# A change to a kernel

A Trainium2 kernel in raw Bass. Each change is traced through the code before it is run; then its result is given, and at the end why.

## The inputs

The reference program's inputs, by name, type and shape:

~~~text
x: float32 [3125, 32]
src: int32 [100000]
dst: int32 [100000]
edge_attr_4: float32 [100000, 4]
L0_gnn_W1: float32 [64, 64]
L0_gnn_b1: float32 [64]
L0_gnn_W2: float32 [64, 128]
L0_gnn_b2: float32 [128]
L0_gnn_W3: float32 [128, 64]
L0_gnn_b3: float32 [64]
L0_gnn_W4: float32 [64, 32]
L0_gnn_b4: float32 [32]
L2_gnn_weight: float32 [32, 32]
L2_gnn_bias: float32 [32]
L3_gnn_Wl1: float32 [32, 256]
L3_gnn_Wr1: float32 [32, 256]
L3_gnn_att1: float32 [8, 32]
L3_gnn_b1: float32 [32]
L3_gnn_g1: float32 [32]
L3_gnn_be1: float32 [32]
L3_gnn_Wl2: float32 [32, 256]
L3_gnn_Wr2: float32 [32, 256]
L3_gnn_att2: float32 [8, 32]
L3_gnn_b2: float32 [32]
L3_gnn_g2: float32 [32]
L3_gnn_be2: float32 [32]
L3_gnn_Wl3: float32 [32, 256]
L3_gnn_Wr3: float32 [32, 256]
L3_gnn_att3: float32 [8, 32]
L3_gnn_b3: float32 [32]
L3_gnn_g3: float32 [32]
L3_gnn_be3: float32 [32]
~~~

## The kernel

This version passes the check below. Parts that the changes do not touch are left out, as marked.

~~~python
from contextlib import ExitStack
import numpy as np
import concourse.bass as bass
from concourse import mybir
ALU = mybir.AluOpType
ACT = mybir.ActivationFunctionType
AX = mybir.AxisListType
F32 = mybir.dt.float32
BF16 = mybir.dt.bfloat16
I32 = mybir.dt.int32
P = 128
N = 3125
C = 32
E = 100000
W = -(-N // P)
LAST = N - (W - 1) * P
BLOCK = 256
BLOCKS = -(-E // BLOCK)
STEPS = -(-(BLOCKS + W - 1) // 8) * 8
SLOTS = 2 * STEPS
G = SLOTS // 8
HALF = G // 2
ROWS = 4
NO_NODE = 8191
HID = 64
H = 8
HC = H * C
LAYERS = 3
JB = 16
SG = SLOTS // JB
BIG = 1e30
EPS = 1e-5
TAB = C + 3 * C // 2
ZC = HC + H
DVE_SLOTS = 3
NT = -(-(W * P) // 512)
YT = -(-2 * W // 4)
assert G % 4 == 0 and SLOTS % JB == 0 and SG % 4 == 0
def build(nc, x, edge_blocks, L0, W_gcn, b_gcn, gat, out):
    with ExitStack() as ctx:
        def sb(name, shape, dt=F32):
            return ctx.enter_context(nc.sbuf_tensor(name, shape, dt))
        def sem(name):
            return ctx.enter_context(nc.semaphore(name))
        ps = ctx.enter_context(nc.psum_tensor("ps", [P, 8, 512], F32))
        table = nc.dram_tensor("table", [W * P, TAB], F32).ap()
        turned_dram = nc.dram_tensor("turned_dram", [G, P, 8 * P], BF16).ap()
        xs_dram = nc.dram_tensor("xs_dram", [G, P, 8 * C], F32).ap()
        X = sb("X", [P, W, C])
        T1 = sb("T1", [P, W, C])
        T2 = sb("T2", [P, W, C])
        nodecol = sb("nodecol", [P, 12, W])
        acc = sb("acc", [P, W, 272])
        src = sb("src", [P, SLOTS + 16])
        dloc = sb("dloc", [P, SLOTS])
        gone = sb("gone", [P, SLOTS])
        last = sb("last", [P, SLOTS], BF16)
        logit = sb("logit", [P, SLOTS, H])
        order1 = sb("order1", [P, SG, P])
        order2 = sb("order2", [P, SG, P])
# ... lines 61 to 67 left out
        hot = sb("hot", [P, 2, 8, P])
        turned = sb("turned", [P, 2, 8 * P], BF16)
        xwin = sb("xwin", [P, 2, 4, 3 * C], BF16)
        xT = sb("xT", [P, 2, 512])
        ident = sb("ident", [P, P])
        identb = sb("identb", [P, P], BF16)
        iota = sb("iota", [P, P])
# ... lines 75 to 100 left out
        block_no = sb("block_no", [P, 4], I32)
        win = sb("win", [P, 16, W + 1])
        win_i = sb("win_i", [P, 2, W + 1], I32)
        anyreset = sb("anyreset", [P, 2])
        resetrow = sb("resetrow", [1, 2, P])
        powers = [nodecol[:, 2, :], nodecol[:, 4, :], nodecol[:, 2, :], nodecol[:, 7, :], nodecol[:, 2, :]] \
            + [bn[:, 1, :]] * LAYERS + [nodecol[:, 2, :]]
        hotf = hot[:, :, :, :].rearrange("p b j n -> p (b j n)")
        selfcol = hotf[:, 0:4 * W * H].rearrange("p (k w h) -> p k w h", k=4, w=W)
        rest = hotf[:, 4 * W * H:4 * W * H + W * C].rearrange("p (w c) -> p w c", w=W)
        tabf = hotf[:, 0:W * TAB]
        tab = tabf.rearrange("p (w c) -> p w c", w=W)
        xsring = rows[:, :, :, :].rearrange("p b j c -> p (b j c)")[:, 0:4 * 8 * C].rearrange(
            "p (q j c) -> p q j c", q=4, j=8)
        tabparts = tabf.bitcast(BF16).rearrange("p (w c) -> p w c", w=W)
        accf = acc[:, :, :].rearrange("p w c -> p (w c)")
        dst_i = accf[:, 0:1024].bitcast(I32)
        dst_all = accf[:, 1024:2048]
        junk = accf[:, 2048:3072]
        step_no = accf[:, 3072:3072 + STEPS + 4]
        step_win = accf[:, 3500:3500 + STEPS + 4]
        step_blk = accf[:, 3930:3930 + STEPS + 4]
        step_tmp = accf[:, 4360:4360 + STEPS + 4]
        spreads = [t.rearrange("p (g j h) -> p g j h", g=SG, j=JB)
                   for t in (logit[:, :, :].rearrange("p s h -> p (s h)"), accf[:, 0:SLOTS * H])]
# ... lines 126 to 148 left out
        px = [o1[:, k * 2176:(k + 1) * 2176].rearrange("p (j c) -> p j c", j=8) for k in range(2)]
# ... lines 150 to 163 left out
        blocks_in = sem("blocks_in")
        blocks_floated = sem("blocks_floated")
        slots_turned = sem("slots_turned")
        slots_copied = sem("slots_copied")
        flags_spread = sem("flags_spread")
        flags_turned = sem("flags_turned")
        flags_copied = sem("flags_copied")
        table_ready = sem("table_ready")
        table_stored = sem("table_stored")
        begun = sem("begun")
        idx_ready = sem("idx_ready")
        gathered = [sem(f"gathered{b}") for b in range(2)]
        hot_made, hotb_made, halves_made = sem("hot_made"), sem("hotb_made"), sem("halves_made")
        px_made_pool = sem("px_made_pool")
        hot_turned = sem("hot_turned")
        turned_made = sem("turned_made")
        turned_stored = [sem(f"turned_stored{b}") for b in range(2)]
        turned_in = [sem(f"turned_in{b}") for b in range(2)]
        xwin_in = [sem(f"xwin_in{b}") for b in range(2)]
        xd_summed = sem("xd_summed")
        xs_copied = sem("xs_copied")
        lin_copied, prod_made, prod_summed = sem("lin_copied"), sem("prod_made"), sem("prod_summed")
        x_turned = sem("x_turned")
        xT_copied = sem("xT_copied")
        h1_summed, h1_made = sem("h1_summed"), sem("h1_made")
        h2_summed, h2_made = sem("h2_summed"), sem("h2_made")
        h3_summed, h3_made = sem("h3_summed"), sem("h3_made")
        agg_summed = sem("agg_summed")
        acc_added = sem("acc_added")
        srchot_made, degree_summed = sem("srchot_made"), sem("degree_summed")
        z_summed, logit_made = sem("z_summed"), sem("logit_made")
        xs_stored = [sem(f"xs_stored{b}") for b in range(2)]
        xs_in = [sem(f"xs_in{q}") for q in range(4)]
        px_made, p_made = sem("px_made"), sem("p_made")
        root_asked, root_done = sem("root_asked"), sem("root_done")
        order_staged = sem("order_staged")
        order_turned, order_copied = sem("order_turned"), sem("order_copied")
# ... lines 201 to 207 left out
        h3_biased, linked = sem("h3_biased"), sem("linked")
        out_stored = sem("out_stored")
        block = ctx.enter_context(nc.Block())
        def pipelined(eng, both, front, back):
            front(0, 0)
            with eng.Fori(0, HALF - 1) as i:
                both((i, 1), (i, 0))
                both((i + 1, 0), (i, 1))
            both((HALF - 1, 1), (HALF - 1, 0))
            back(HALF - 1, 1)
        def pipelined_by_three(eng, steps):
            end = HALF - 1
            steps((0, 0), None, None, None)
            steps((0, 1), (0, 0), None, None)
            steps((1, 0), (0, 1), (0, 0), None)
            with eng.Fori(0, HALF - 2) as i:
                steps((i + 1, 1), (i + 1, 0), (i, 1), (i, 0))
                steps((i + 2, 0), (i + 1, 1), (i + 1, 0), (i, 1))
            steps((end, 1), (end, 0), (end - 1, 1), (end - 1, 0))
            steps(None, (end, 1), (end, 0), (end - 1, 1))
            steps(None, None, (end, 1), (end, 0))
            steps(None, None, None, (end, 1))
        n_gat = {3 + l: l for l in range(LAYERS)}
        def pool_gathers(pool, pas):
            def group(i, b):
                done = pas * G + 2 * i + b
                pool.wait_ge(table_stored, 16 * (pas + 1))
                pool.wait_ge(idx_ready, done + 1)
                if pas == 0:
                    pool.wait_ge(x_turned, 2 * i + b + 1)
                elif pas < 3:
                    pool.wait_ge(agg_summed, done - 1)
                else:
                    pool.wait_ge(x_turned, (pas - 2) * G + 2 * i + b + 1)
                    pool.wait_ge(xs_copied, (pas - 3) * G + 2 * i + b + 1)
                pool.sem_inc(begun, 1)
                for j in range(8):
                    pool.indirect_dma_start(
                        rows[:, b, j, :], None, table,
                        bass.IndirectOffsetOnAxis(ap=idx[:, b, j:j + 1], axis=0)).then_inc(gathered[b], 16)
            with pool.Fori(0, HALF) as i:
                group(i, 0)
                group(i, 1)
        def weigh(eng, i, q, lo, hi):
            return eng.tensor_tensor(
                px[q % 2][:, lo:hi, 0:HC].rearrange("p j (h c) -> p j h c", h=H),
                logit[:, bass.ds(32 * i + 8 * q + lo, hi - lo), :].unsqueeze(3).broadcast_to([P, hi - lo, H, C]),
                xsring[:, q, lo:hi, :].unsqueeze(2).broadcast_to([P, hi - lo, H, C]), ALU.mult)
        def pool_weighs(pool, l):
            pool.wait_ge(weighed, l + 1)
            def group(i, q):
                pool.wait_ge(agg_summed, (3 + l) * G + 4 * i + q - 1)
                pool.wait_ge(xs_in[q], 16 * (l * (G // 4) + i + 1))
                weigh(pool, i, q, DVE_SLOTS, 8)
                sl = bass.ds(32 * i + 8 * q, 8)
                pool.tensor_tensor(px[q % 2][:, :, HC + H:HC + 2 * H], endmax[:, sl, :],
                                   last[:, sl].unsqueeze(2).broadcast_to([P, 8, H]), ALU.mult
                                   ).then_inc(px_made_pool, 1)
            with pool.Fori(0, G // 4) as i:
                for q in range(4):
                    group(i, q)
        @block.gpsimd
        def _(pool):
            pool.iota(iota[:, :], [[1, P]], 0, 0, allow_small_or_imprecise_dtypes=True).then_inc(consts_made, 1)
            pool.memset(ones[:, :], 1.0).then_inc(consts_made, 1)
            pool.wait_ge(consts_made, 2)
            pool.affine_select(ident[:, :], ones[:, :], [[-1, P]], ALU.is_equal, 0.0, 0, 1).then_inc(consts_made, 1)
            pool.iota(step_no[:, 0:STEPS], [[1, STEPS]], 0, 0, allow_small_or_imprecise_dtypes=True).then_inc(consts_made, 1)
            pool.iota(step_no[:, STEPS:STEPS + 4], [[P, 4]], 0, 1, allow_small_or_imprecise_dtypes=True
                      ).then_inc(consts_made, 1)
            pool.iota(lastmask[:, :], [[0, 1]], 0, 1, allow_small_or_imprecise_dtypes=True).then_inc(consts_made, 1)
            pool.wait_ge(steps_made, 1)
            for g in range(4):
                pool.indirect_dma_start(
                    blocks_i[:, g, :], None, edge_blocks,
                    bass.IndirectOffsetOnAxis(ap=block_no[:, g:g + 1], axis=0)).then_inc(blocks_in, 16)
            pool_gathers(pool, 0)
            pool_gathers(pool, 1)
# ... lines 286 to 290 left out
        def window_of(eng, code, k):
            return nc.s_assert_within(eng.snap((code >> (5 * k)) & 31), 0, W - 1,
                                      skip_runtime_bounds_check_because="DVE clamps the windows that it packs")
        def load_windows(sp, which, i, b):
            done = which * G + 2 * i + b
            sp.wait_ge(xd_summed, done + 1)
            code = sp.value_load(packed[0:1, bass.ds(2 * i + b, 1)], min_val=0, max_val=(1 << 20) - 1)
            for k in range(4):
                w = window_of(sp, code, k)
                sp.dma_start(xwin[:, b, k, :], table[bass.ds(w * P, P), C:TAB].bitcast(BF16)
                             ).then_inc(xwin_in[b], 16)
        def sp_pass0(sp):
            sp.wait_ge(table_stored, 16)
            def front(i, b):
                load_windows(sp, 0, i, b)
            def back(i, b):
                sp.wait_ge(turned_made, 2 * i + b + 1)
                sp.dma_start(turned_dram[bass.ds(2 * i + b, 1), :, :].rearrange("a p c -> (a p) c"),
                             turned[:, b, :]).then_inc(turned_stored[b], 16)
            pipelined(sp, lambda f, k: (front(*f), back(*k)), front, back)
            for b in range(2):
                sp.wait_ge(turned_stored[b], 16 * (HALF + 1))
        def sp_gather_side(sp, l):
            sp.wait_ge(table_stored, 16 * (l + 4))
            def front(i, b):
                load_windows(sp, l + 1, i, b)
                sp.dma_start(turned[:, b, :], turned_dram[bass.ds(2 * i + b, 1), :, :].rearrange("a p c -> (a p) c")
                             ).then_inc(turned_in[b], 16)
            def back(i, b):
                sp.wait_ge(xs_copied, l * G + 2 * i + b + 3)
                sp.dma_start(xs_dram[bass.ds(2 * i + b, 1), :, :].rearrange("a p c -> (a p) c"),
                             xs[:, b, :, :].rearrange("p j c -> p (j c)")).then_inc(xs_stored[b], 16)
            pipelined(sp, lambda f, k: (front(*f), back(*k)), front, back)
            for b in range(2):
                sp.wait_ge(xs_stored[b], 16 * ((l + 1) * HALF + 1))
        def sp_sum_side(sp, l):
            sp.wait_ge(x_turned, (l + 2) * G + 2)
            def group(i, q):
                sp.wait_ge(px_made, l * G + 4 * i + q + 1)
                sp.wait_ge(px_made_pool, l * G + 4 * i + q + 1)
                sp.dma_start(xsring[:, q, :, :].rearrange("p j c -> p (j c)"),
                             xs_dram[bass.ds(4 * i + q, 1), :, :].rearrange("a p c -> (a p) c")
                             ).then_inc(xs_in[q], 16)
            with sp.Fori(0, G // 4) as i:
                for q in range(4):
                    group(i, q)
        def store_table(sp, n):
            sp.wait_ge(table_ready, n + 1)
            sp.dma_start(table.rearrange("(w p) c -> p w c", p=P), tab[:, :, :]).then_inc(table_stored, 16)
        @block.sync
        def _(sp):
            full = BLOCKS // P
            sp.dma_start(dst_i[:, 0:full * BLOCK].rearrange("p (g r) -> p g r", g=full),
                         edge_blocks[0:full * P, BLOCK:2 * BLOCK].rearrange("(p g) r -> p g r", g=full)
                         ).then_inc(edges_in, 16)
            sp.wait_ge(x_zeroed, 2)
            sp.dma_start(dst_i[0:BLOCKS - full * P, full * BLOCK:(full + 1) * BLOCK],
                         edge_blocks[full * P:BLOCKS, BLOCK:2 * BLOCK]).then_inc(edges_in, 16)
# ... lines 349 to 380 left out
        def act_pass0(act):
            def front(i, b):
                g = 2 * i + b
                act.wait_ge(hot_turned, g + 1)
                act.wait_ge(turned_stored[b], 16 * (i + 1))
                act.activation(turned[:, b, :], ps[:, 0:2, :].rearrange("p k c -> p (k c)"), ACT.Copy
                               ).then_inc(turned_made, 1)
            def front2(i, b):
                act.wait_ge(x_turned, 2 * i + b + 3)
                act.activation(xT[:, b, :], ps[:, 3, :], ACT.Copy).then_inc(xT_copied, 1)
            def back(i, b):
                g = 2 * i + b
                act.wait_ge(h1_summed, g + 1)
                act.activation(h1, ps[:, 4, :], ACT.Relu, bias=bcol[:, 0:1]).then_inc(h1_made, 1)
            def back2(i, b):
                g = 2 * i + b
                act.wait_ge(h2_summed, g + 1)
                act.activation(h2, ps[:, 5:7, :].rearrange("p k c -> p (k c)"), ACT.Relu, bias=bcol[:, 1:2]
                               ).then_inc(h2_made, 1)
            def steps(ahead, f, k, behind):
                if k:
                    back(*k)
                    back2(*k)
                if f:
                    front2(*f)
                if ahead:
                    front(*ahead)
            pipelined_by_three(act, steps)
        def pair(b, k):
            n = 2 + 2 * ((4 * b + k) % 3)
            return ps[:, n:n + 2, :]
        def act_gather_side(act, l):
            base = (l + 1) * G
            def front(i, b):
                g = 2 * i + b
                act.wait_ge(gathered[b], 128 * ((3 + l) * HALF + i + 1))
                act.wait_ge(xs_stored[b], 16 * (l * HALF + i + 1))
                act.activation(xs[:, b, :, :], rows[:, b, :, 0:C], ACT.Copy).then_inc(xs_copied, 1)
                act.wait_ge(x_turned, base + g + 3)
                act.activation(xT[:, b, :], ps[:, b, :], ACT.Copy).then_inc(xT_copied, 1)
            def back(i, b):
                for k in range(4):
                    act.wait_ge(z_summed, l * 4 * G + 8 * i + 4 * b + k + 1)
                    act.activation(lin[:, b, 2 * k:2 * k + 2, :], pair(b, k)[:, :, HC:ZC], ACT.Copy
                                   ).then_inc(lin_copied, 1)
            def both(f, k):
                back(*k)
                front(*f)
            pipelined(act, both, front, back)
        def act_sum_side(act, l):
            act.wait_ge(maxima_taken, (l + 1) * (SG // 4))
            act.activation(logit[:, :, :], logit[:, :, :], ACT.Exp).then_inc(weighed, 1)
            act.wait_ge(weighed, l + 1)
            def group(i, b):
                act.wait_ge(agg_summed, (3 + l) * G + 2 * i + b - 1)
                sl = bass.ds(16 * i + 8 * b, 8)
                act.activation(px[b][:, :, HC:HC + H], logit[:, sl, :], ACT.Copy).then_inc(p_made, 1)
            with act.Fori(0, HALF) as i:
                group(i, 0)
                group(i, 1)
        def act_small(act, n, rows_):
            act.wait_ge(small_turned, n + 1)
            for k in range(NT):
                c = min(512, W * P - 512 * k)
                act.activation(nodeT[0:rows_, 512 * k:512 * k + c], ps[0:rows_, k, 0:c], ACT.Copy
                               ).then_inc(small_copied, 1)
        def act_root(act, n):
            act.wait_ge(root_asked, n + 1)
            act.activation(root[:, 0:powers[n].shape[1]], powers[n], ACT.Sqrt).then_inc(root_done, 1)
# ... lines 450 to 487 left out
        def pe_dst_rows(pe, b, bank):
            for j in range(8):
                q = 64 * (j % 2) + C
                for s in range(3):
                    mm = pe.matmul(ps[q:q + C, bank, (j // 2) * P:(j // 2 + 1) * P],
                                   xwin[:, b, j // 2, s * C:(s + 1) * C], turned[:, b, j * P:(j + 1) * P],
                                   start=(s == 0), stop=(s == 2))
            mm.then_inc(xd_summed, 1)
        def pe_src_rows(pe, b, bank):
            for j in range(8):
                q = 64 * (j % 2)
                for s in range(3):
                    mm = pe.matmul(ps[q:q + C, bank, (j // 2) * P:(j // 2 + 1) * P],
                                   rowparts[b][:, j, 2 * C + s * C:2 * C + (s + 1) * C], identb[:, :],
                                   start=(s == 0), stop=(s == 2))
            mm.then_inc(x_turned, 1)
        def pe_pass0(pe):
            def front_a(i, b):
                pe.wait_ge(hotb_made, 2 * i + b + 1)
                for j in range(8):
                    mm = pe.matmul(ps[:, j // 4, (j % 4) * P:(j % 4 + 1) * P], hotb[:, b, j, :], identb[:, :],
                                   start=True, stop=True)
                mm.then_inc(hot_turned, 1)
            def front_b(i, b):
                pe.wait_ge(turned_made, 2 * i + b + 1)
                pe.wait_ge(xwin_in[b], 64 * (i + 1))
                pe_dst_rows(pe, b, 3)
            def front_c(i, b):
                pe.wait_ge(gathered[b], 128 * (i + 1))
                pe_src_rows(pe, b, 3)
            def back_a(i, b):
                g = 2 * i + b
                pe.wait_ge(xT_copied, g + 1)
                pe.matmul(ps[:, 4, :], w1[:, :], xT[:, b, :], start=True, stop=True).then_inc(h1_summed, 1)
            def back_b(i, b):
                pe.wait_ge(h1_made, 2 * i + b + 1)
                for q in range(2):
                    mm = pe.matmul(ps[:, 5 + q, :], w2[:, q, :], h1, start=True, stop=True)
                mm.then_inc(h2_summed, 1)
            def back_c(i, b):
                pe.wait_ge(h2_made, 2 * i + b + 1)
                for j in range(8):
                    at = (j % 2) * 512 + (j // 2) * P
                    mm = pe.matmul(ps[:, 7, j * HID:(j + 1) * HID], h2[:, at:at + P], w3[:, :], start=True, stop=True)
                mm.then_inc(h3_summed, 1)
            def back_d(i, b):
                pe.wait_ge(h3_made, 2 * i + b + 1)
                pe.wait_ge(hot_made, 2 * i + b + 1)
                pe.wait_ge(acc_added, 8 * i + 4 * b + 1)
                for j in range(8):
                    k = j // 2
                    mm = pe.matmul(ps[:, 2, k * (HID + 1):(k + 1) * (HID + 1)], hot[:, b, j, :], h3[:, j, :],
                                   start=(j % 2 == 0), stop=(j % 2 == 1))
                mm.then_inc(agg_summed, 1)
            def steps(ahead, f, k, behind):
                for step, group in ((back_a, k), (front_b, f), (back_d, behind), (back_b, k), (front_c, f),
                                    (front_a, ahead), (back_c, k)):
                    if group:
                        step(*group)
            pipelined_by_three(pe, steps)
        def pe_gcn(pe, pas):
            base = pas * G
            def group(i, b):
                g = base + 2 * i + b
                if pas == 1:
                    pe.wait_ge(srchot_made, 4 * i + 2 * b + 2)
                    for j in range(8):
                        pe.matmul(ps[:, 7, 0:W], srchot[:, b, j, 0:P], srchot[:, b, j, P:P + W],
                                  start=False, stop=False, skip_group_check=True)
                pe.wait_ge(hot_made, g + 1)
                pe.wait_ge(gathered[b], 128 * (pas * HALF + i + 1))
                pe.wait_ge(acc_added, 4 * g - 3)
                for j in range(8):
                    k = j // 2
                    mm = pe.matmul(ps[:, b, k * 3 * C:(k + 1) * 3 * C], hotb[:, b, j, :],
                                   rowparts[b][:, j, 2 * C:5 * C],
                                   start=(j % 2 == 0), stop=(j % 2 == 1))
                mm.then_inc(agg_summed, 1)
            if pas == 1:
                pe.wait_ge(zeros_made, 1)
# ... lines 568 to 575 left out
        def pe_gather_side(pe, l):
            base = (l + 1) * G
            def front_a(i, b):
                pe.wait_ge(turned_in[b], 16 * (l * HALF + i + 1))
                pe.wait_ge(xwin_in[b], 64 * ((l + 1) * HALF + i + 1))
                pe_dst_rows(pe, b, b)
            def front_b(i, b):
                pe.wait_ge(gathered[b], 128 * ((3 + l) * HALF + i + 1))
                pe_src_rows(pe, b, b)
            def back(i, b):
                pe.wait_ge(xT_copied, base + 2 * i + b + 1)
                for k in range(4):
                    n = l * 4 * G + 8 * i + 4 * b + k
                    pe.wait_ge(prod_made, n + 1 + (b == 0 and k < 2))
                    for q in range(2):
                        mm = pe.matmul(pair(b, k)[:, q, 0:ZC], xT[:, b, k * P:(k + 1) * P], wcat[l][:, q, :],
                                       start=True, stop=True)
                    mm.then_inc(z_summed, 1)
            def both(f, k):
                front_a(*f)
                back(*k)
                front_b(*f)
            pe.wait_ge(zn_read, (l + 1) * W)
            pipelined(pe, both, lambda i, b: (front_a(i, b), front_b(i, b)), back)
        def pe_order(pe, l):
            for n in range(SG // 4):
# ... lines 602 to 604 left out
                for k in range(4):
                    mm = pe.transpose(ps[:, n % 4, k * P:(k + 1) * P], staged[:, n % 2, k * P:(k + 1) * P], ident[:, :])
                mm.then_inc(order_turned, 1)
            for k in range(2):
                pe.wait_ge(carry_asked, 4 * l + 2 * k + 1 + 2)
                pe.transpose(ps[0:1, 4, 0:P], carrycol[:, 2 * k:2 * k + 1], ident[:, :]).then_inc(carry_turned, 1)
                pe.wait_ge(carry_asked, 4 * l + 2 * k + 2 + 2)
                pe.transpose(ps[:, 5, 0:1], carry[0:1, 2 * k + 1, :], ident[0:1, 0:1]).then_inc(carry_turned, 1)
            pe.wait_ge(back_asked, l + 1)
            for n in range(SG // 4):
                if n >= 4:
                    pe.wait_ge(back_copied, l * (SG // 4) + n - 3)
                for k in range(4):
                    mm = pe.transpose(ps[:, n % 4, k * P:(k + 1) * P], order1[:, 4 * n + k, :], ident[:, :])
                mm.then_inc(back_turned, 1)
        def pe_sum_side(pe, l):
            def group(i, b):
                g = l * G + 2 * i + b
                pe.wait_ge(halves_made, 2 * g + 2)
                pe.wait_ge(p_made, g + 1)
                pe.wait_ge(px_made, g + 5)
                pe.wait_ge(px_made_pool, g + 5)
                pe.wait_ge(acc_added, 12 * G + 4 * g - 3)
                for j in range(8):
                    mm = pe.matmul(ps[:, 4 * b + j // 2, 0:HC + 2 * H], hot[:, b, j, :], px[b][:, j, :],
                                   start=(j % 2 == 0), stop=(j % 2 == 1))
                mm.then_inc(agg_summed, 1)
            with pe.Fori(0, HALF) as i:
                group(i, 0)
                group(i, 1)
        def pe_small(pe, n, src_, cols, weight):
            pe.wait_ge(small_asked, n + 1)
            for w in range(W):
                mm = pe.transpose(ps[0:cols, w // 4, (w % 4) * P:(w % 4 + 1) * P], src_[:, w, 0:cols], ident[:, :])
            mm.then_inc(small_turned, 1)
            pe.wait_ge(small_copied, NT * (n + 1))
            if weight is not None:
                for w in range(W):
                    mm = pe.matmul(out_at(w), nodeT[0:cols, w * P:(w + 1) * P], weight, start=True, stop=True)
                mm.then_inc(small_summed, 1)
        def out_at(w):
            return ps[:, 7, w * C:(w + 1) * C] if w < 16 else ps[:, 0, (w - 16) * C:(w - 15) * C]
        def pe_self_sums(pe, l):
            for w in range(W):
                if w >= 8:
                    pe.wait_ge(zn_read, l * W + w - 7)
                pe.matmul(ps[:, w % 8, 0:ZC], nodeT[0:C, w * P:(w + 1) * P], wsum[l][:, :],
                          start=True, stop=True).then_inc(zn_summed, 1)
# ... lines 653 to 666 left out
                                   start=(t == 0), stop=(t == 1))
            mm.then_inc(y_summed, 1)
            for s in range(2):
                pe.wait_ge(bn_asked, 2 * l + s + 1)
                pe.matmul(ps[:, 1 + s, 0:C], ones[:, :], bn[:, 0, :], start=True, stop=True).then_inc(bn_summed, 1)
        @block.tensor
        def _(pe):
            pe.sem_inc(xd_summed, 2)
            pe.sem_inc(x_turned, 2)
            for b in range(2):
                pe.sem_inc(turned_stored[b], 16)
                pe.sem_inc(xs_stored[b], 16)
            pe.sem_inc(xs_copied, 2)
            pe.sem_inc(prod_made, 3)
            pe.sem_inc(acc_added, 1)
            pe.wait_ge(consts_made, 6)
            pe.wait_ge(counts_made, 1)
            pe.matmul(ps[:, 0, 0:W - 1], ones[:, :], win[:, 0, 1:W], start=True, stop=True).then_inc(counts_summed, 1)
            pe.wait_ge(blocks_floated, 1)
            for g in range(4):
                for rp in range(2):
                    for k in range(4):
                        r, hf = 2 * rp + k // 2, k % 2
                        at = r * BLOCK + hf * P
                        mm = pe.transpose(ps[:, 2 * g + rp, k * P:(k + 1) * P], blocks_f[:, g, at:at + P], ident[:, :])
# ... lines 692 to 711 left out
            for l in range(LAYERS):
# ... lines 713 to 717 left out
                pe_attention_out(pe, l)
        def wide(ap, cols):
            return ap.unsqueeze(2).broadcast_to([ap.shape[0], ap.shape[1], cols])
        def down(ap, k):
            return ap.unsqueeze(1).broadcast_to([ap.shape[0], k, ap.shape[1]])
        @block.vector
        def _(v):
            chain = [0]
            def link(ins):
                chain[0] += 1
                ins.then_inc(linked, 1)
                v.wait_ge(linked, chain[0])
            def tt(o, a, b, op):
                link(v.tensor_tensor(o, a, b, op))
            def ts(o, a, s1, s2, op0, op1=ALU.bypass):
                link(v.tensor_scalar(o, a, s1, s2, op0, op1))
            def stt(o, a, s_, b, op0, op1):
                link(v.scalar_tensor_tensor(o, a, s_, b, op0, op1))
            def cp(o, a):
                link(v.tensor_copy(o, a))
            asked = [0]
            def rsqrt():
                x_ = powers[asked[0]]
                asked[0] += 1
                v.sem_inc(root_asked, 1)
                v.wait_ge(root_done, asked[0])
                r_, t_ = root[:, 0:x_.shape[1]], root[:, C:C + x_.shape[1]]
                link(v.reciprocal(r_, r_))
                tt(t_, x_, r_, ALU.mult)
                tt(t_, t_, r_, ALU.mult)
                ts(t_, t_, -0.5, 1.5, ALU.mult, ALU.add)
                tt(x_, r_, t_, ALU.mult)
            def layernorm(of):
                mean, var = nodecol[:, 1, :], nodecol[:, 2, :]
                link(v.tensor_reduce(mean, of, AX.X, ALU.add))
                ts(mean, mean, 1.0 / C, None, ALU.mult)
                tt(T2[:, :, :], of, wide(mean, C), ALU.subtract)
                tt(rest[:, :, :], T2[:, :, :], T2[:, :, :], ALU.mult)
                link(v.tensor_reduce(var, rest[:, :, :], AX.X, ALU.add))
                ts(var, var, 1.0 / C, EPS, ALU.mult, ALU.add)
                rsqrt()
                tt(X[:, :, :], T2[:, :, :], wide(var, C), ALU.mult)
            def give_table(of):
                hi, mid, lo = (tabparts[:, :, (2 + k) * C:(3 + k) * C] for k in range(3))
                cp(tab[:, :, 0:C], of)
                cp(hi, of)
                tt(T2[:, :, :], of, hi, ALU.subtract)
                cp(mid, T2[:, :, :])
                tt(T2[:, :, :], T2[:, :, :], mid, ALU.subtract)
                cp(lo, T2[:, :, :])
                v.sem_inc(table_ready, 1)
            def out_parts():
                return [(slice(0, 16), ps[:, 7, :].rearrange("p (w c) -> p w c", c=C)),
                        (slice(16, W), ps[:, 0, 0:(W - 16) * C].rearrange("p (w c) -> p w c", c=C))]
            def make_hot(i, b, to, made):
                v.tensor_tensor(to[:, b, :, :], wide(dloc[:, bass.ds(16 * i + 8 * b, 8)], P),
                                down(iota[:, :], 8), ALU.is_equal).then_inc(made, 1)
            def stage(pas, i, b):
                v.wait_ge(gathered[b], 128 * (pas * HALF + i + 1))
                v.tensor_copy(idx[:, b, :], src[:, bass.ds(16 * i + 8 * b + 16, 8)]).then_inc(idx_ready, 1)
            def add_steps(pas, i, b, banks, cols, between=()):
                g = pas * G + 2 * i + b
                code = v.value_load(packed[0:1, bass.ds(2 * i + b, 1)], min_val=0, max_val=(1 << 20) - 1)
                windows = [window_of(v, code, k) for k in range(4)]
                v.wait_ge(agg_summed, g + 1)
                for k, w in enumerate(windows):
                    at = acc[:, bass.ds(w, 1), 0:cols].rearrange("p a c -> p (a c)")
                    v.wait_ge(acc_added, 4 * g + k + 1)
                    v.tensor_tensor(at, at, banks[k], ALU.add).then_inc(acc_added, 1)
                    if k < len(between):
                        between[k]()
# ... lines 789 to 858 left out
            tt(last[:, :], sltmp, valid, ALU.mult)
            def in_order(ap):
                return ap.rearrange("p (j g) -> p g j", j=JB).unsqueeze(3).broadcast_to([P, SG, JB, H])
            cp(spreads[0], in_order(prevf))
# ... lines 863 to 886 left out
            def bias0(i, b):
                g = 2 * i + b
                v.wait_ge(h3_summed, g + 1)
                v.tensor_tensor(h3[:, :, 0:HID], ps[:, 7, :].rearrange("p (j c) -> p j c", j=8),
                                down(b3row[:, :], 8), ALU.add).then_inc(h3_biased, 1)
                v.wait_ge(h3_biased, g + 1)
                v.tensor_scalar(h3[:, :, 0:HID], h3[:, :, 0:HID], 0.0, None, ALU.max).then_inc(h3_made, 1)
            def steps0(ahead, f, k, behind):
                if ahead:
                    if k:
                        v.wait_ge(hot_turned, 2 * ahead[0] + ahead[1] - 1)
                    make_hot(*ahead, hotb, hotb_made)
                if behind:
                    add0(*behind)
                if f:
                    make_hot(*f, hot, hot_made)
                    stage(0, *f)
                if k:
                    bias0(*k)
            def add0(i, b):
                add_steps(0, i, b, [ps[:, 2, k * (HID + 1):(k + 1) * (HID + 1)] for k in range(4)], HID + 1)
            pipelined_by_three(v, steps0)
            v.wait_ge(acc_added, 4 * G + 1)
            v.sem_inc(small_asked, 1)
            count, most, inv, rs, dis, out_rs = (nodecol[:, k, :] for k in (0, 1, 3, 4, 5, 7))
            cp(count, acc[:, :, HID])
            ts(most, count, 1.0, None, ALU.max)
            link(v.reciprocal(inv, most))
            cp(rs, most)
            ts(empty[:, :], count, 0.0, -BIG, ALU.is_equal, ALU.mult)
            v.wait_ge(small_summed, 1)
            tt(T1[:, :, :], wide(count, C), down(b4row[:, :], W), ALU.mult)
            for w, o in out_parts():
                tt(T1[:, w, :], T1[:, w, :], o, ALU.add)
            tt(T1[:, :, :], T1[:, :, :], wide(inv, C), ALU.mult)
            tt(T1[:, :, :], T1[:, :, :], X[:, :, :], ALU.add)
# ... lines 923 to 926 left out
            def gcn(pas):
                def front(i, b):
                    if pas == 1:
                        sl = bass.ds(16 * i + 8 * b, 8)
                        v.tensor_tensor(srchot[:, b, :, 0:P], wide(src_b[:, sl], P), down(iota[:, :], 8), ALU.is_equal
                                        ).then_inc(srchot_made, 1)
                        v.tensor_tensor(srchot[:, b, :, P:P + W], wide(src_a[:, sl], W), down(iota[:, 0:W], 8),
                                        ALU.is_equal).then_inc(srchot_made, 1)
                    make_hot(i, b, hotb, hot_made)
                    stage(pas, i, b)
                def back(i, b):
                    add_steps(pas, i, b, [ps[:, b, k * 3 * C:(k + 1) * 3 * C] for k in range(4)], 3 * C)
# ... lines 939 to 984 left out
            def scans(l):
                begin = newF[:, :, :].rearrange("p a b -> p (a b)")
                end = newR[:, :, :].rearrange("p a b -> p (a b)")
                L = SG * P
                def carries(k, column, resets):
                    cp(carrycol[:, 2 * k:2 * k + 1], column)
                    v.sem_inc(carry_asked, 1)
                    v.wait_ge(carry_turned, 2 + 4 * l + 2 * k + 1)
                    cp(carry[0:1, 2 * k, :], ps[0:1, 4, 0:P])
                    link(v.memset(carry[0:1, 2 * k + 1, :], -BIG))
                    got = carry[0:1, 2 * k, :].rearrange("p (j h) -> p h j", h=H)
                    res = resets.rearrange("p (j h) -> p h j", h=H)
                    to = carry[0:1, 2 * k + 1, :].rearrange("p (j h) -> p h j", h=H)
                    for h in range(H):
                        if k == 0:
                            o, a, c = to[:, h, 1:JB], res[:, h, 0:JB - 1], got[:, h, 0:JB - 1]
                        else:
                            o, a, c = to[:, h, JB - 2::-1], res[:, h, JB - 1:0:-1], got[:, h, JB - 1:0:-1]
                        link(v.tensor_tensor_scan(o, a, c, -BIG, ALU.add, ALU.max))
                    v.sem_inc(carry_asked, 1)
                    v.wait_ge(carry_turned, 2 + 4 * l + 2 * k + 2)
                    cp(carrycol[:, 2 * k + 1:2 * k + 2], ps[:, 5, 0:1])
                    return carrycol[:, 2 * k + 1:2 * k + 2]
                v.wait_ge(order_copied, (l + 1) * (SG // 4))
                link(v.tensor_tensor_scan(o2, begin, o1, -BIG, ALU.add, ALU.max))
                c = carries(0, o2[:, L - 1:L], resetrow[0:1, 0, :])
                link(v.tensor_tensor_scan(o2, begin, o1, c, ALU.add, ALU.max))
                link(v.tensor_tensor_scan(o1[:, ::-1], end[:, ::-1], o2[:, ::-1], -BIG, ALU.add, ALU.max))
                c = carries(1, o1[:, 0:1], resetrow[0:1, 1, :])
                link(v.tensor_tensor_scan(o1[:, ::-1], end[:, ::-1], o2[:, ::-1], c, ALU.add, ALU.max))
                v.sem_inc(back_asked, 1)
                by_stretch = [t.rearrange("p s h -> p (s h)").rearrange("p (j x) -> p j x", j=JB)
                              for t in (logit[:, :, :], endmax)]
                for n in range(SG // 4):
                    v.wait_ge(back_copied, l * (SG // 4) + n + 1)
                    lg, m = (t[:, :, 4 * n * H:4 * (n + 1) * H] for t in by_stretch)
                    v.tensor_tensor(lg, lg, m, ALU.subtract).then_inc(maxima_taken, 1)
            def stage_orders(l):
                view = logit[:, :, :].rearrange("p (j g) h -> p g j h", j=JB)
                v.wait_ge(logit_made, (l + 1) * G)
                for n in range(SG // 4):
                    if n >= 2:
                        v.wait_ge(order_turned, l * (SG // 4) + n - 1)
                    v.tensor_copy(staged[:, n % 2, :].rearrange("p (g j h) -> p g j h", g=4, j=JB),
                                  view[:, 4 * n:4 * n + 4, :, :]).then_inc(order_staged, 1)
            for l in range(LAYERS):
                give_table(X[:, :, :])
                v.sem_inc(small_asked, 1)
                for w in range(W):
# ... lines 1034 to 1036 left out
                    stt(prodself[:, w, :], ps[:, w % 8, 0:HC], 0.0, attrow[l][:, :], ALU.max, ALU.mult)
                    v.tensor_copy(lself[:, w, :], ps[:, w % 8, HC:ZC]).then_inc(zn_read, 1)
                selfsum = selfcol[:, 0, :, :]
                v.wait_ge(table_stored, 16 * (l + 4))
# ... lines 1041 to 1044 left out
                def back(i, b):
                    g = l * G + 2 * i + b
                    for k in range(4):
                        v.wait_ge(lin_copied, 4 * g + k + 1)
                        v.scalar_tensor_tensor(prod[b][:, 2 * k:2 * k + 2, :], pair(b, k)[:, :, 0:HC], 0.0,
                                               down(attrow[l][:, :], 2), ALU.max, ALU.mult).then_inc(prod_made, 1)
                    v.wait_ge(prod_made, 4 * g + 7)
                    sums = zsum[:, b, :]
                    v.tensor_reduce(sums, prod[b].rearrange("p j (h c) -> p (j h) c", h=H), AX.X, ALU.add
                                    ).then_inc(prod_summed, 1)
                    v.wait_ge(prod_summed, 2 * g + 1)
                    v.tensor_tensor(sums, sums, lin[:, b, :, :].rearrange("p j h -> p (j h)"), ALU.add
                                    ).then_inc(prod_summed, 1)
                    v.wait_ge(prod_summed, 2 * g + 2)
                    sl = bass.ds(16 * i + 8 * b, 8)
                    v.tensor_tensor(logit[:, sl, :], sums.rearrange("p (j h) -> p j h", h=H), wide(gone[:, sl], H),
                                    ALU.add).then_inc(logit_made, 1)
                pipelined(v, lambda f, k: (back(*k), stage(3 + l, *f)), lambda i, b: None, back)
                stage_orders(l)
                scans(l)
                def match(i, q, half):
                    v.tensor_tensor(hot[:, q % 2, 4 * half:4 * half + 4, :],
                                    wide(dloc[:, bass.ds(32 * i + 8 * q + 4 * half, 4)], P), down(iota[:, :], 4),
                                    ALU.is_equal).then_inc(halves_made, 1)
                def weigh_rows(i, q):
                    v.wait_ge(xs_in[q], 16 * (l * (G // 4) + i + 1))
                    weigh(v, i, q, 0, DVE_SLOTS).then_inc(px_made, 1)
                def step(add, make):
                    work = () if make is None else (lambda: match(*make, 0), lambda: match(*make, 1),
                                                    lambda: weigh_rows(*make))
                    if add is None:
                        for w in work:
                            w()
                    else:
                        i, q = add
                        add_steps(3 + l, 2 * i + q // 2, q % 2,
                                  [ps[:, 4 * (q % 2) + k, 0:HC + 2 * H] for k in range(4)], HC + 2 * H, work)
                v.wait_ge(weighed, l + 1)
                v.wait_ge(acc_zeroed, l + 1)
                step(None, (0, 0))
                step(None, (0, 1))
                with v.Fori(0, G // 4 - 1) as i:
# ... lines 1087 to 1141 left out
def kernel(**inputs):
# ... lines 1143 to 1148 left out
    def given(name, a):
        a = _np.ascontiguousarray(a)
        arrays[f"in_{name}"] = a
        return nc.dram_tensor(f"in_{name}", a.shape, _mybir.dt.from_np(a.dtype), kind="ExternalInput").ap()
# ... lines 1153 to 1164 left out
    out = nc.dram_tensor("out_0", (N, C), _mybir.dt.from_np(_np.dtype("float32")), kind="ExternalOutput").ap()
# ... lines 1166 to 1169 left out
~~~

## The check

Each version is built for the chip and then run in the instruction-level simulator with its race detector on. The run must end, and the outputs must be finite and agree with the reference within bounds. A version can fail by a data race, a semaphore race, a deadlock, NaN or inf, wrong values, a read of memory that it has not written, or a refusal by the build. The simulator fills memory that was never written with NaN and refuses most reads of bytes that still belong to an earlier tile.

## Change 1, to the kernel above

~~~diff
--- before.py
+++ after.py
@@ -45,6 +45,7 @@
         ps = ctx.enter_context(nc.psum_tensor("ps", [P, 8, 512], F32))
         table = nc.dram_tensor("table", [W * P, TAB], F32).ap()
         turned_dram = nc.dram_tensor("turned_dram", [G, P, 8 * P], BF16).ap()
+        hot_dram = nc.dram_tensor("hot_dram", [G, P, 8 * P], F32).ap()
         xs_dram = nc.dram_tensor("xs_dram", [G, P, 8 * C], F32).ap()
         X = sb("X", [P, W, C])
         T1 = sb("T1", [P, W, C])
@@ -110,6 +111,9 @@
         rest = hotf[:, 4 * W * H:4 * W * H + W * C].rearrange("p (w c) -> p w c", w=W)
         tabf = hotf[:, 0:W * TAB]
         tab = tabf.rearrange("p (w c) -> p w c", w=W)
+        hotring = [hot[:, 0, :, :], hot[:, 1, :, :],
+                   turned[:, :, :].rearrange("p a b -> p (a b)").bitcast(F32).rearrange("p (j n) -> p j n", j=8),
+                   xT[:, :, :].rearrange("p a b -> p (a b)").rearrange("p (j n) -> p j n", j=8)]
         xsring = rows[:, :, :, :].rearrange("p b j c -> p (b j c)")[:, 0:4 * 8 * C].rearrange(
             "p (q j c) -> p q j c", q=4, j=8)
         tabparts = tabf.bitcast(BF16).rearrange("p (w c) -> p w c", w=W)
@@ -173,7 +177,9 @@
         begun = sem("begun")
         idx_ready = sem("idx_ready")
         gathered = [sem(f"gathered{b}") for b in range(2)]
-        hot_made, hotb_made, halves_made = sem("hot_made"), sem("hotb_made"), sem("halves_made")
+        hot_made, hotb_made = sem("hot_made"), sem("hotb_made")
+        hot_stored = [sem(f"hot_stored{b}") for b in range(2)]
+        hot_in = [sem(f"hot_in{q}") for q in range(4)]
         px_made_pool = sem("px_made_pool")
         hot_turned = sem("hot_turned")
         turned_made = sem("turned_made")
@@ -305,11 +311,15 @@
                 load_windows(sp, 0, i, b)
             def back(i, b):
                 sp.wait_ge(turned_made, 2 * i + b + 1)
+                sp.wait_ge(hot_made, 2 * i + b + 1)
                 sp.dma_start(turned_dram[bass.ds(2 * i + b, 1), :, :].rearrange("a p c -> (a p) c"),
                              turned[:, b, :]).then_inc(turned_stored[b], 16)
+                sp.dma_start(hot_dram[bass.ds(2 * i + b, 1), :, :].rearrange("a p c -> (a p) c"),
+                             hot[:, b, :, :].rearrange("p j n -> p (j n)")).then_inc(hot_stored[b], 16)
             pipelined(sp, lambda f, k: (front(*f), back(*k)), front, back)
             for b in range(2):
                 sp.wait_ge(turned_stored[b], 16 * (HALF + 1))
+                sp.wait_ge(hot_stored[b], 16 * (HALF + 1))
         def sp_gather_side(sp, l):
             sp.wait_ge(table_stored, 16 * (l + 4))
             def front(i, b):
@@ -325,15 +335,15 @@
                 sp.wait_ge(xs_stored[b], 16 * ((l + 1) * HALF + 1))
         def sp_sum_side(sp, l):
             sp.wait_ge(x_turned, (l + 2) * G + 2)
-            def group(i, q):
-                sp.wait_ge(px_made, l * G + 4 * i + q + 1)
-                sp.wait_ge(px_made_pool, l * G + 4 * i + q + 1)
-                sp.dma_start(xsring[:, q, :, :].rearrange("p j c -> p (j c)"),
-                             xs_dram[bass.ds(4 * i + q, 1), :, :].rearrange("a p c -> (a p) c")
-                             ).then_inc(xs_in[q], 16)
-            with sp.Fori(0, G // 4) as i:
-                for q in range(4):
-                    group(i, q)
+            sp.wait_ge(order_turned, (l + 1) * (SG // 4))
+            sp.wait_ge(z_summed, (l + 1) * 4 * G)
+            for g in range(G):
+                q = g % 4
+                sp.wait_ge(px_made, l * G + g + 1)
+                sp.wait_ge(px_made_pool, l * G + g + 1)
+                sp.dma_start(xsring[:, q, :, :].rearrange("p j c -> p (j c)"), xs_dram[g, :, :]).then_inc(xs_in[q], 16)
+                sp.wait_ge(agg_summed, (3 + l) * G + g - 3)
+                sp.dma_start(hotring[q].rearrange("p j n -> p (j n)"), hot_dram[g, :, :]).then_inc(hot_in[q], 16)
         def store_table(sp, n):
             sp.wait_ge(table_ready, n + 1)
             sp.dma_start(table.rearrange("(w p) c -> p w c", p=P), tab[:, :, :]).then_inc(table_stored, 16)
@@ -618,20 +628,20 @@
                     mm = pe.transpose(ps[:, n % 4, k * P:(k + 1) * P], order1[:, 4 * n + k, :], ident[:, :])
                 mm.then_inc(back_turned, 1)
         def pe_sum_side(pe, l):
-            def group(i, b):
-                g = l * G + 2 * i + b
-                pe.wait_ge(halves_made, 2 * g + 2)
+            def group(i, q):
+                g = l * G + 4 * i + q
+                pe.wait_ge(hot_in[q], 16 * (l * (G // 4) + i + 1))
                 pe.wait_ge(p_made, g + 1)
                 pe.wait_ge(px_made, g + 5)
                 pe.wait_ge(px_made_pool, g + 5)
                 pe.wait_ge(acc_added, 12 * G + 4 * g - 3)
                 for j in range(8):
-                    mm = pe.matmul(ps[:, 4 * b + j // 2, 0:HC + 2 * H], hot[:, b, j, :], px[b][:, j, :],
+                    mm = pe.matmul(ps[:, 4 * (q % 2) + j // 2, 0:HC + 2 * H], hotring[q][:, j, :], px[q % 2][:, j, :],
                                    start=(j % 2 == 0), stop=(j % 2 == 1))
                 mm.then_inc(agg_summed, 1)
-            with pe.Fori(0, HALF) as i:
-                group(i, 0)
-                group(i, 1)
+            with pe.Fori(0, G // 4) as i:
+                for q in range(4):
+                    group(i, q)
         def pe_small(pe, n, src_, cols, weight):
             pe.wait_ge(small_asked, n + 1)
             for w in range(W):
@@ -676,6 +686,7 @@
             for b in range(2):
                 pe.sem_inc(turned_stored[b], 16)
                 pe.sem_inc(xs_stored[b], 16)
+                pe.sem_inc(hot_stored[b], 16)
             pe.sem_inc(xs_copied, 2)
             pe.sem_inc(prod_made, 3)
             pe.sem_inc(acc_added, 1)
@@ -899,6 +910,7 @@
                 if behind:
                     add0(*behind)
                 if f:
+                    v.wait_ge(hot_stored[f[1]], 16 * (f[0] + 1))
                     make_hot(*f, hot, hot_made)
                     stage(0, *f)
                 if k:
@@ -907,6 +919,8 @@
                 add_steps(0, i, b, [ps[:, 2, k * (HID + 1):(k + 1) * (HID + 1)] for k in range(4)], HID + 1)
             pipelined_by_three(v, steps0)
             v.wait_ge(acc_added, 4 * G + 1)
+            for b in range(2):
+                v.wait_ge(hot_stored[b], 16 * (HALF + 1))
             v.sem_inc(small_asked, 1)
             count, most, inv, rs, dis, out_rs = (nodecol[:, k, :] for k in (0, 1, 3, 4, 5, 7))
             cp(count, acc[:, :, HID])
@@ -1062,16 +1076,11 @@
                 pipelined(v, lambda f, k: (back(*k), stage(3 + l, *f)), lambda i, b: None, back)
                 stage_orders(l)
                 scans(l)
-                def match(i, q, half):
-                    v.tensor_tensor(hot[:, q % 2, 4 * half:4 * half + 4, :],
-                                    wide(dloc[:, bass.ds(32 * i + 8 * q + 4 * half, 4)], P), down(iota[:, :], 4),
-                                    ALU.is_equal).then_inc(halves_made, 1)
                 def weigh_rows(i, q):
                     v.wait_ge(xs_in[q], 16 * (l * (G // 4) + i + 1))
                     weigh(v, i, q, 0, DVE_SLOTS).then_inc(px_made, 1)
                 def step(add, make):
-                    work = () if make is None else (lambda: match(*make, 0), lambda: match(*make, 1),
-                                                    lambda: weigh_rows(*make))
+                    work = () if make is None else (lambda: weigh_rows(*make),)
                     if add is None:
                         for w in work:
                             w()
~~~

### Trace

1. Hunks, in order.
 - (a) DRAM tensor `hot_dram` [104, 128, 1024] F32.
 - (b) `hotring`: four [P, 8, 128] F32 views on `hot[:,0]`, `hot[:,1]`, all of `turned` (bitcast) and all of `xT`.
 - (c) `halves_made` goes; `hot_stored[2]` and `hot_in[4]` come.
 - (d) `sp_pass0` stores `hot` to `hot_dram` and waits at the end.
 - (e) `sp_sum_side` is unrolled over g, with two more opening waits, and loads `hotring[q]`.
 - (f) `pe_sum_side` runs by i, q and reads `hotring[q]`.
 - (g) PE adds 16 to each `hot_stored` at the start.
 - (h) `steps0` waits before `make_hot` into `hot`; one more wait follows pass 0.
 - (i) `match` goes; `work` has one entry.

2. Constants. BLOCKS = 391, W = 25, STEPS = 416, SLOTS = 832, G = 104, HALF = 52, SG = 52. G // 4 = 26, so i, q covers g = 0 to 103 exactly.

3. Ring views. `turned` is [P, 2, 1024] BF16 = 4096 bytes per partition = 1024 F32 = 8 × 128. `xT` is 2 × 512 F32 = 1024. Sizes agree. SBUF does not grow. Each view starts at its tensor's first byte, so the 4-byte start that the Trainium skill (SBUF) asks of F32 is not disturbed. The code shows bitcasts from F32 to BF16 and I32; the widening one is new, with an even last dimension of 2048 giving 1024. The matmul keeps an F32 stationary operand in SBUF and an F32 moving one, as before.

4. Is the stored data what `match` made? `make_hot` compares `dloc[:, bass.ds(16 * i + 8 * b, 8)]`, slots 8g to 8g+7, with `iota`. `match` compared slots 32i + 8q + 4·half, also 8g to 8g+7. `gcn` still uses `dloc` in between. Group g of `hot_dram` has the matrix of group g, and `f` in `pipelined_by_three` runs through all 104 groups. The values agree.

5. `hot_stored` counts. PE starts each at 16. `make_hot` for (0, b) waits for 16, so no store can precede the initial increment. Its store raises the count to 32; (1, b) waits for 32; (26, b) for 432, the start plus 26 stores; (51, b) for 832. The final count is 16·53 = 848, which SP and the vector engine both await. The next store on that semaphore needs the next `hot_made`, which follows the wait, so two stores never share one semaphore in flight. The PE read of `hot` by group g−2 is still closed by `add0(*behind)`, which awaits `agg_summed` before `make_hot`.

6. Does the extra wait in SP's `back` close a cycle? SP runs load(g+1), back(g), load(g+2). back(g) needs `hot_made` g+1. The vector engine makes it in the step with f = g, after `add0(g−2)` and after the store of g−2. `add0(g−2)` needs `back_d(g−2)` on PE, which comes after `front_b(g)`. `front_b(g)` needs the windows of g, which SP loads before back(g−1); that load needs `xd_summed` g+1, meaning group g−2 is done, since the semaphore starts at 2. `back_d(g−2)` also needs `bias0(g−2)`, done in the earlier step f = g−1. The store of g−2 needs only load(g−1) and `hot_made` of g−2. Trip 0 passes on the initial 16 and the initial 2. Every edge points to earlier work, so no cycle forms.

7. `hot` after pass 0: `hotf` serves `rest`, `selfcol` and `tab`. The added `v.wait_ge(hot_stored[b], 16 * (HALF + 1))` stands before those vector writes. SP awaits the same count before any read of `hot_dram`, so the DRAM read after write has the full completion count that the Trainium skill (DMA) asks for.

8. Sum side, first loads of a layer.
 - Slot 3, `xT`: could PE still read it? `z_summed >= (l + 1) * 4 * G` is the last gather-side matmul that reads it. Activation's writes precede that through `xT_copied`.
 - Slot 2, `turned`: `pe_dst_rows` precedes the last z matmul on PE, and the Trainium skill (TensorE) says matmuls complete in program order; the DMA that filled it was awaited through `turned_in`.
 - Slots 0 and 1: `tab` was read by the table store, awaited as `table_stored`. `selfsum` work precedes `stage_orders` on the vector engine, and `order_turned >= (l + 1) * 13` follows that. SP now writes `hot` during `scans`, earlier than `match` did. The printed lines of `scans`, `act_sum_side` and `weigh` name none of `hot`, `selfcol`, `turned` or `xT`. Views defined in lines left out (126 to 163) and the omitted part of `pe_order` cannot be checked.

9. Ring reuse. For g the wait is `agg_summed >= (3 + l) * G + g - 3`, so group g−4, the previous user of slot g % 4, is done. At g = 0 to 3 it asks for at most (3+l)·104, all of the earlier passes. At g = 52, group 48 is done; at 103, group 99. PE awaits `hot_in[q]` at 16·(26l + i + 1): 16 at first, 416 at the end of layer 0, and SP issues 26 loads per slot and layer. A second load of a slot starts only after PE consumed the first, so the counts do not mix.

10. Deadlock on the sum side? PE group g needs `px_made` g+5 and SP asks g+1, so the four-count offset is intact (its increment is left out). SP at g needs the weighing of g−4 and aggregation of g−4. The vector engine adds g, then weighs g+2, which needs `xs_in` of g+2. Before that load SP must pass hot(g+1), which needs aggregation of g−3, already done. Pool and activation need aggregation of g−2. The chain advances. With one entry in `work`, `between[0]` still runs after the `agg_summed` wait, so `px[q % 2]` is free.

11. PE side. Banks `4 * (q % 2) + j // 2` equal the former `4 * b + j // 2`, and the `acc_added` wait is unchanged, so the evacuation order by bank holds. `xs_dram[g, :, :]` is [P, 256], matching the xsring slice.

12. Leaving the layer. Next-layer writes into `turned` come after SP's `table_stored` wait, hence after the vector engine's last add and PE's last read. Activation's next `xT` write awaits `x_turned`, later than the sum-side matmuls on PE. The next `tab` write comes after the last add.

13. Removed name: `halves_made` has no remaining printed use. Semaphores grow by five; the total is not formed, since some definitions are left out.

14. Weighing. No printed line gives a fault. The riskiest new access is SP's early load into `hotring`, which overwrites `turned`, `xT` and `hot` during the scans; the `z_summed` and `order_turned` waits close it as far as shown. What remains is an unseen alias or the widening bitcast. The forecast is a pass.

Verdict before the run: it passes the check (chance of passing: 82 in 100).

### Result

The version passed the check. It also gave the right result on a Trainium2 chip.

## Why change 1 passed

A near version failed with a data race:

~~~text
RaceCondition: Single-core race (core 0)
WRITE(hot) without proper synchronization with prior op READ(hot) that updates hot_stored0 to 848, but this WRITE only waited on hot_stored0 >= 832. The prior op is SDMA packets on HWDGE queue of SP (qSPDynamicHW) engines 0,1,2,3,4,5,6,7,8,9,10,11,12,13,14,15 (#626 on engine 0).
Prior Instruction I-1213 :  SP DMACopy wait:S[hot_made]>=103 out=[dt.float32@hot_dram_set+13369344:[[1024, 128], [1, 1024]]] in=[dt.float32@hot_set:[[2048, 128], [1, 1024]]] queue=qSPDynamicHW mode=Copy oob_is_err=True cce_op=AluOpType.bypass single_packet=False ant_dge_precooked=True  update:S[hot_stored0]+=16
[cut]
~~~

From that version to this one (the hunks that bear on the fault; 2 others are left out):

~~~diff
--- before.py
+++ after.py
@@ -926,4 +920,6 @@
             pipelined_by_three(v, steps0)
             v.wait_ge(acc_added, 4 * G + 1)
+            for b in range(2):
+                v.wait_ge(hot_stored[b], 16 * (HALF + 1))
             v.sem_inc(small_asked, 1)
             count, most, inv, rs, dis, out_rs = (nodecol[:, k, :] for k in (0, 1, 3, 4, 5, 7))
~~~

The weakest place is the end of pass 0. In pass 0 `hot` is now also a DMA source: SP stores it to `hot_dram`, and the vector engine later reuses its bytes through `hotf` as `rest`, `selfcol` and `tab`. Before the change no printed DMA stored `hot` there; PE's reads were covered by `v.wait_ge(agg_summed, g + 1)` in `add_steps`.

PE's initial 16 plus 52 stores brings each semaphore to 848. The last `make_hot` on buffer 0, for (51, 0), waits for 16·52 = 832, which covers the stores of buffer 0 only up to group 100. The store of group 102, the printed I-1213 with `hot_made` >= 103, takes `hot_stored0` to 848. SP's own wait for 848 holds back SP, not the vector engine.

In the near version a later write to `hot` had only 832 behind it, as the message says; likely it is a vector write through `hotf` after pass 0, for the message does not name the instruction. The added `v.wait_ge(hot_stored[b], 16 * (HALF + 1))` asks for 848 on both semaphores before those writes.

The deciding rule is in the message: a write must be ordered after the pending read is complete, here by a wait for the count that the read reaches. The Trainium skill's DMA page agrees: only the full increment shows completion.

The trace in hindsight. The forecast was right. Step 7 decided it, with the counts of step 5: 832 inside the loop, 848 after it. Step 6 says "The store of g−2 needs only load(g−1) and `hot_made` of g−2"; `back` also has `sp.wait_ge(turned_made, 2 * i + b + 1)`, so it needs `turned_made` g−1 too. Step 3 says "Each view starts at its tensor's first byte"; `hot[:, 1, :, :]` starts 1024 F32 elements into `hot`, which is still a multiple of 4 bytes.

Step 8 rested on unseen views and `pe_order`, step 10 on the unseen initial increment of `px_made` and the unseen loop body. The pass settles, for the simulator, the early load during the scans, the widening bitcast and the absence of a cycle; the right result on the chip is a separate run.

To carry over. When a change adds a DMA that reads a double buffer, compare the loop's last wait with the semaphore's final count, and check that the engine which reuses those bytes afterwards is held behind the final count, by its own wait or by a signal from an engine that has waited for it.
